# A change to a kernel

A Trainium2 kernel in raw Bass. Each change is traced through the code before it is run; then its result is given, and at the end why.

## The inputs

From the reference program:

~~~python
kernel_name = 'mk_macaron_d2_jaxref_r4_e44e8f'
~~~

The reference program's inputs, by name, type and shape:

~~~text
L0_attn_x: float32 [2, 2048, 256]
L0_attn_Wq: float32 [256, 256]
L0_attn_Wk: float32 [256, 256]
L0_attn_Wv: float32 [256, 256]
L0_attn_Wff: float32 [256, 256]
L0_attn_bff: float32 [256]
L0_ffn_gate_w: float32 [6, 256]
L0_ffn_gate_b: float32 [6]
L0_ffn_ew1: float32 [6, 256, 256]
L0_ffn_ew2: float32 [6, 256, 256]
L0_ffn_ew3: float32 [6, 256, 256]
L0_ffn_fc1: float32 [256, 256]
L0_ffn_fc2: float32 [256, 256]
L0_ffn_fc3: float32 [256, 256]
L1_attn_w_q: float32 [256, 256]
L1_attn_w_k: float32 [256, 256]
L1_attn_w_v: float32 [256, 256]
L1_attn_w_o: float32 [256, 256]
L1_attn_rel_emb: float32 [65, 16]
L1_ffn_wf: float32 [256, 256]
L1_ffn_uf: float32 [256, 256]
L1_ffn_bf: float32 [256]
L1_ffn_wi: float32 [256, 256]
L1_ffn_ui: float32 [256, 256]
L1_ffn_bi: float32 [256]
L1_ffn_wc: float32 [256, 256]
L1_ffn_uc: float32 [256, 256]
L1_ffn_bc: float32 [256]
L1_ffn_wo: float32 [256, 256]
L1_ffn_uo: float32 [256, 256]
L1_ffn_bo: float32 [256]
L1_ffn_in_c: float32 [256]
~~~

## The kernel

This version passes the check below. Parts that the changes do not touch are left out, as marked.

~~~python
from contextlib import ExitStack
import numpy as np
import concourse.bass as bass
from concourse import mybir
ALU = mybir.AluOpType
ACT = mybir.ActivationFunctionType
F32 = mybir.dt.float32
BF16 = mybir.dt.bfloat16
F32R = mybir.dt.float32r
AX_X = mybir.AxisListType.X
P = 128
D = 256
C = D // P
NB, S = 2, 2048
TOK = NB * S
TT = TOK // P
BLK = 512
TB = BLK // P
# ... lines 19 to 21 left out
H, DH = 16, 16
HC = P // DH
# ... lines 24 to 26 left out
        self.nc, self.io = nc, io
# ... lines 28 to 35 left out
        first = [n for n in nums if n - 1 not in nums]
        after = [n + 1 for n in nums if n + 1 not in nums]
# ... lines 38 to 47 left out
    def sb(name, shape, dt=F32):
        return ctx.enter_context(nc.sbuf_tensor(name, shape, dt))
    k.X = sb("X", [P, TT, D])
    k.xn = sb("xn", [P, 2, TB, D])
# ... lines 52 to 55 left out
    k.psum = ctx.enter_context(nc.psum_tensor("psum", [P, 8, BLK], F32))
# ... lines 57 to 59 left out
    def sb(name, shape):
        return ctx.enter_context(k.nc.sbuf_tensor(f"{name}{n}", shape, F32))
# ... lines 62 to 70 left out
        self.xn = sem("ln_xn")
# ... lines 72 to 113 left out
        for half in range(2):
            body(it * 2 + half, half, False)
    for half in range(2):
# ... lines 117 to 121 left out
        for half in range(2):
            body(it * 2 + half, half, False)
    for half in range(2):
# ... lines 125 to 127 left out
        for half in range(2):
            body(it * 2 + half, half, 2)
    for half in range(2):
        body(blocks - 2 + half, half, 1 - half)
def load_stage(k, ctx):
    nc, io = k.nc, k.io
# ... lines 134 to 146 left out
def moe_stage(k, ctx, run):
    nc, io = k.nc, k.io
    sem = lambda name: k.semaphore(f"moe{run}_{name}")
    with ExitStack() as local:
        def sb(name, shape, dt=F32):
            return local.enter_context(nc.sbuf_tensor(f"moe{run}_{name}", shape, dt))
        NW = 3 * C * D
# ... lines 154 to 176 left out
        s_w = sem("weights")
# ... lines 178 to 196 left out
        with nc.Block() as block:
            @block.sync
            def _(sp):
                sp.wait_ge(s_zero, 1)
                sp.dma_start(gwT[:, :, :], io["gwT"][:, :, :]).then_inc(s_w, 16)
                sp.dma_start(gb[:, :], io["gb"][:, :]).then_inc(s_w, 16)
                sp.dma_start(tie[:, :], io["tie"][:, :]).then_inc(s_w, 16)
                for e in range(E + 1):
# ... lines 205 to 212 stand in the diff
                ln.pool_rstd(pool, 0, 0)
                def blockwise(n, half, last):
# ... lines 215 to 223 left out
            def _(pe):
                def transpose(n, half, c):
                    if c == 0:
                        pe.wait_ge(ln.xn, n + 1)
# ... lines 228 to 331 left out
            def _(dve):
# ... lines 333 to 394 left out
                def split(e):
                    dve.wait_ge(w_hi, e + 1)
                    part = slice(e * NW, (e + 1) * NW)
# ... lines 398 to 400 left out
                dve.wait_ge(s_w, 16 * 3)
# ... lines 402 to 423 left out
NH = NB * H
KT = S // P
QB = S // BLK
REL = 32
BAND = REL + P
SKEW = BAND + 1
NEG = -1e18
GROUP = 4
VW = DH + 1
VP = 32
def batch(n):
    return n // (NBLK // NB)
def within(n):
    return n % (NBLK // NB)
# ... lines 438 to 444 stand in the diff
    k.RD = dram(k, "reciprocals", (NH, S))
# ... lines 446 to 461 stand in the diff
    with ExitStack() as local:
        def sb(name, shape, dt=F32):
            return local.enter_context(nc.sbuf_tensor(f"qkvc_{name}", shape, dt))
        NW = 3 * C * D
        HW = H // 2 * REL
# ... lines 467 to 471 left out
        cs = sb("rope", [P, 2, S])
# ... lines 473 to 476 left out
        hmask = sb("hmask", [P, HC])
# ... lines 478 to 482 left out
        s_w = sem("weights")
# ... lines 484 to 496 left out
        W_DMAS = 5
        with nc.Block() as block:
            @block.sync
            def _(sp):
                sp.dma_start(w_in[:, :], io["attn1_w"][:, 0:NW]).then_inc(s_w, 16)
                sp.dma_start(cs[:, :, :], io["rope"][:, :, :]).then_inc(s_w, 16)
                sp.dma_start(hmask[:, :], io["hmask"][:, :]).then_inc(s_w, 16)
                sp.dma_start(relt[:, :, :], io["relT"][:, :, :]).then_inc(s_w, 16)
                row = io["rel"][0:1, :].unsqueeze(1).to_broadcast([P, H, DH])
                sp.dma_start(rel0row[:, :, :], row).then_inc(s_w, 16)
                def store(n, u):
                    kind, e = u // 2, u % 2
                    sp.wait_ge(lo_ready, n * NU + u + 1)
                    dst = k.QC[kind][:, e, bass.ds(batch(n) * H, H), :, bass.ds(within(n) * BLK, BLK)]
                    sp.dma_start(dst.rearrange("t h p c -> (h p) t c"), parts[:, u, :, :].bitcast(F32)).then_inc(s_parts[u], 16)
                def store_rel(n, half):
                    sp.wait_ge(b_free, 2 + n * 2 + 2)
                    dst = k.TD[bass.ds(batch(n) * H, H), :, bass.ds(within(n) * TB, TB), :].rearrange("h p t j -> p h (t j)")
# ... lines 515 to 707 left out
PARTS_ROWS = 3 * DH
TILE_ROWS = 64
FULL_BANKS = 3
WIDE = 2 * BLK
# ... lines 712 to 715 left out
def qkv_full_stage(k, ctx, V):
    nc, io = k.nc, k.io
    sem = lambda name: k.semaphore(f"qkvf_{name}")
    with ExitStack() as local:
        def sb(name, shape, dt=F32):
            return local.enter_context(nc.sbuf_tensor(f"qkvf_{name}", shape, dt))
        NW = 3 * C * D
# ... lines 723 to 729 left out
        s_w = sem("weights")
# ... lines 731 to 743 left out
                def store(n, u):
                    kind, m = u // C, u % C
                    sp.wait_ge(lo_ready, CREDIT + n * NU + u + 1)
                    dst = k.QF[kind][:, bass.ds(batch(n) * D + m * P, P), bass.ds(within(n) * BLK, BLK)]
                    sp.dma_start(dst.rearrange("t p c -> p t c"), parts[:, u, :, :].bitcast(F32)).then_inc(s_parts[u], 16)
# ... lines 749 to 871 left out
def heads_full_stage(k, ctx, V):
    nc, io = k.nc, k.io
    sem = lambda name: k.semaphore(f"full_{name}")
    with ExitStack() as local:
        def sb(name, shape, dt=F32):
            return local.enter_context(nc.sbuf_tensor(f"full_{name}", shape, dt))
# ... lines 878 to 881 left out
        osb = sb("out", [P, 2, BLK])
        mx = sb("tops", [P, 2, KT, 2])
        mm = sb("top", [P, 2, KT])
        rows = sb("rows", [KT, 2, P], F32R)
# ... lines 886 to 899 left out
        pv_done = sem("pv_done")
# ... lines 901 to 906 left out
        o_free = sem("o_free")
        o_stored = [sem(f"o_stored{r}") for r in range(2)]
# ... lines 909 to 914 left out
        def segment(q, left):
            out = [(1, (q + 1) % 4, p) for p in range(AHEAD, SEG)] if left else []
            if left > 1:
                out += [(2, (q + 2) % 4, p) for p in range(AHEAD) if p != ROW_AT]
            return out
        ROW_KT = (SEG - AHEAD + ROW_AT) // 2 - 1
        with nc.Block() as block:
            @block.sync
            def _(sp):
                def load(i, q):
                    sp.wait_ge(pv_done, i * KT + KT)
                    row = bass.ds(i * DH, DH)
                    for base in (0, TILE_ROWS):
                        sp.dma_start(q_sb[base:base + 2 * DH, q, :].bitcast(F32), k.QF[0][0:2, row, :]).then_inc(qk_loaded[q], 16)
                        sp.dma_start(q_sb[base + 2 * DH:base + 3 * DH, q, :].bitcast(F32), k.QF[0][0, row, :]).then_inc(qk_loaded[q], 16)
                        sp.dma_start(k_sb[base:base + DH, q, :].bitcast(F32), k.QF[1][0, row, :]).then_inc(qk_loaded[q], 16)
                        sp.dma_start(k_sb[base + DH:base + 3 * DH, q, :].bitcast(F32), k.QF[1][0:2, row, :]).then_inc(qk_loaded[q], 16)
                def row_load(i, q):
                    sp.wait_ge(row_done, 1 + i + 1)
                    for base in (0, TILE_ROWS):
                        at = base + PARTS_ROWS
                        dst = q_sb[at:at + 1, q, :].bitcast(F32)
                        sp.dma_start(dst, rows[:, q % 2, :].bitcast(F32)).then_inc(row_loaded[q], 16)
                def store(j, r):
                    sp.wait_ge(o_free, 1 + j + 1)
                    for b in range(QB):
                        cols = slice(b * BLK, (b + 1) * BLK)
                        sp.dma_start(k.ND[bass.ds(j * DH, DH), cols], osb[32 * b:32 * b + DH, r, :]).then_inc(o_stored[r], 16)
                        sp.dma_start(k.DD[bass.ds(j, 1), cols], osb[32 * b + DH:32 * b + VW, r, :]).then_inc(o_stored[r], 16)
# ... lines 944 to 952 left out
                def body(i, q):
                    load(i + 3, (q + 3) % 4)
                    store(i - 1, (q + 1) % 2)
                    row_load(i + 1, (q + 1) % 4)
# ... lines 957 to 971 left out
                def body(i, q, left):
                    pool.wait_ge(pv_done, PVC + (i - 1) * KT)
                    src = V[:, bass.ds(i // H, 1), bass.ds(i % H, 1), :, :].rearrange("p a b t d -> p (a b t) d")
                    nc.gpsimd.tensor_copy(vh[:, q % 2, :, 0:DH], src).then_inc(vh_ready, 1)
# ... lines 976 to 1057 left out
                def exps(i, q, kt, units):
                    if units[0] == 0:
                        act.wait_ge(pv_done, PVC + i * KT + kt - 3)
                    for n in units:
                        u = kt * NQ + n
                        act.wait_ge(s_ready, i * NS + u + 1)
                        nc.scalar.activation(pT[:, kt % 4, n * BLK:(n + 1) * BLK], k.psum[:, bank(q, u), :],
                                             ACT.Exp).then_inc(p_ready, 1)
# ... lines 1066 to 1068 left out
                def out(i, r):
                    act.wait_ge(pv_done, PVC + (i + 1) * KT)
                    act.wait_ge(o_stored[r], 16 * (1 + 2 * QB * (i // 2)))
                    nc.scalar.copy(osb[:, r, :], k.psum[:, 7, :]).then_inc(o_free, 1)
                row(0, 0)
                exps(0, 0, 0, (0, 1, 2))
                def body(i, q, left):
                    exps(i, q, 0, (3,))
                    for kt in range(1, KT):
                        exps(i, q, kt, range(NQ))
                        if left and kt == ROW_KT + 1:
                            act.wait_ge(row_loaded[(q + 3) % 4], 32 * ((i + 3) // 4 + (q + 3) % 4 // 3))
                            row(i + 1, (q + 1) % 4)
                    if left:
                        exps(i + 1, (q + 1) % 4, 0, (0, 1, 2))
                    out(i, q % 2)
                full_heads_loop(act, body)
            @block.vector
            def _(dve):
# ... lines 1088 to 1113 left out
                def body(i, q, left):
                    for ahead, h, p in segment(q, left):
                        if p == 1 and ahead == 2:
                            top(i + 1, (q + 1) % 4)
                        far(i + ahead, h, p)
                    if left == 1:
                        top(i + 1, (q + 1) % 4)
                full_heads_loop(dve, body)
NSTEP = KT // 2
# ... lines 1123 to 1131 left out
def step_maxima(n):
    small, large = n, KT - 1 - n
    far = lambda t: max(t * P - REL, 0)
    first = min(far(large), WIDE)
# ... lines 1136 to 1138 left out
    at, second = 0, []
    for t, lo, hi, entry in rest:
        second.append((t, lo, hi, at, entry))
        at = BLK if hi - lo <= BLK else hi - lo
# ... lines 1143 to 1151 left out
def heads_causal_stage(k, ctx, V):
    nc, io = k.nc, k.io
    sem = lambda name: k.semaphore(f"causal_{name}")
    with ExitStack() as local:
        def sb(name, shape, dt=F32):
            return local.enter_context(nc.sbuf_tensor(f"causal_{name}", shape, dt))
        q_sb = sb("q", [P, 4, S], F32R)
        k_sb = sb("k", [P, 4, S], F32R)
# ... lines 1160 to 1174 stand in the diff
        SEG = NF + 1
        LOADS = 8
        PVC = 4 * NSTEP
        PC = NS
        UNITS = [step_units(n) for n in range(NSTEP)]
        MAXIMA = [u for n in range(NSTEP) for u in step_maxima(n)]
# ... lines 1181 to 1186 stand in the diff
        const = sem("const")
        s_ready = sem("s_ready")
        p_ready = sem("p_ready")
        pv_done = sem("pv_done")
# ... lines 1191 to 1193 left out
        mm_ready = sem("mm_ready")
        row_ready = sem("row_ready")
# ... lines 1196 to 1202 stand in the diff
            return 4 + (q + u) % FULL_BANKS
        def slot(q, p):
            return 2 * ((q * SEG + p) % 2)
        def far_of(p):
            return p if p < ROW_AT else p - 1
# ... lines 1208 to 1218 stand in the diff
                out += [(2, (q + 2) % 4, p) for p in range(LEAD) if p != ROW_AT]
            return out
        SIDE = (0, 1, 1, 0, 1)
        ROW_STEP = (SEG - LEAD + ROW_AT + 2) // 3 - 1
# ... lines 1223 to 1247 stand in the diff
                        at = base + PARTS_ROWS
                        dst = q_sb[at:at + 1, q, :].bitcast(F32)
# ... lines 1250 to 1292 stand in the diff
                for q in (2, 3):
                    nc.gpsimd.memset(k_sb[:, q, :].bitcast(F32), 1.0).then_inc(ones, 1)
                pool.wait_ge(const, 1)
                def gather(i, q):
                    pool.wait_ge(pv_done, PVC + (i - 1) * NSTEP)
                    src = V[:, bass.ds(i // H, 1), bass.ds(i % H, 1), :, :].rearrange("p a b t d -> p (a b t) d")
                    nc.gpsimd.tensor_copy(vh[:, q % 2, :, 0:DH], src).then_inc(vh_ready, 1)
                def store_band(i, n):
                    pool.wait_ge(m_free, 2 + i * NF + 3 * n + 3)
                    dst = k.PB[bass.DynSlice(i * KT + n, 2, KT - 1 - 2 * n), 0:P * BAND].rearrange("t (r c) -> r t c", c=BAND)
                    pool.dma_start(dst, band_pair(n)).then_inc(band_stored[n], 16)
                gather(0, 0)
                for p in range(SEG):
                    if p != ROW_AT and far_of(p) % 3 == 2:
                        store_band(0, far_of(p) // 3)
                for p in range(LEAD):
                    if p != ROW_AT and far_of(p) % 3 == 2:
                        store_band(1, far_of(p) // 3)
                def body(i, q, left):
                    if left:
                        gather(i + 1, (q + 1) % 4)
                    for ahead, h, p in segment(q, left):
                        if far_of(p) % 3 == 2:
                            store_band(i + ahead, far_of(p) // 3)
                full_heads_loop(pool, body)
                for n in range(NSTEP):
                    pool.wait_ge(band_stored[n], 16 * NH)
            @block.tensor
            def _(pe):
                def score(i, q, n, x):
# ... lines 1323 to 1333 left out
                    at = slice(base, base + PARTS_ROWS + 1)
# ... lines 1335 to 1339 left out
                def bias(q, n, x):
                    kt, lo, hi = UNITS[n][x]
                    b = bank(q, n * NU + x)
                    for t, diagonal in unit_bias(UNITS[n][x]):
                        at = (t - lo) * P
# ... lines 1345 to 1352 left out
                def weighted(i, q, n):
                    pe.wait_ge(p_ready, PC + i * NS + (n + 1) * NU)
                    if n == 0:
                        pe.wait_ge(vh_ready, i + 1)
                        pe.wait_ge(o_free, i + 1)
                    for kt in (n, KT - 1 - n):
                        for j in range(QB):
                            tiles = range(kt + (j - kt) % QB, KT, QB)
                            if not tiles:
                                continue
                            first = place(n, tiles[0], kt)
# ... lines 1364 to 1414 left out
                def body(i, q, left):
                    ring = segment(q, left)
                    for n in range(NSTEP):
# ... lines 1418 to 1421 left out
                        more = n + 1 < NSTEP or left
# ... lines 1423 to 1440 left out
            def _(act):
                act.sem_inc(p_ready, PC)
                act.sem_inc(o_free, 1)
                act.sem_inc(row_done, 1)
                def exps(i, q, n, units):
                    if units[0] == 0:
                        act.wait_ge(pv_done, PVC + i * NSTEP + n - 1)
                    for x in units:
                        u = n * NU + x
                        kt, lo, hi = UNITS[n][x]
                        first = place(n, lo, kt)
                        act.wait_ge(s_ready, i * NS + u + 1)
                        dst = pT[:, n % 2, first:first + hi - lo, :].rearrange("p t c -> p (t c)")
                        nc.scalar.activation(dst, k.psum[:, bank(q, u), 0:(hi - lo) * P], ACT.Exp).then_inc(p_ready, 1)
# ... lines 1455 to 1477 stand in the diff
                dve.sem_inc(pv_done, PVC)
                dve.sem_inc(m_free, 2)
                for q in (0, 1):
# ... lines 1481 to 1489 stand in the diff
                    kind, pieces = MAXIMA[u]
                    dve.wait_ge(m_ready, i * NF + u + 1)
# ... lines 1492 to 1494 left out
                            last = nc.vector.reduce_max(mx[:, r, t, entry:entry + 1], both[:, off:off + hi - lo], AX_X)
                    else:
# ... lines 1497 to 1505 stand in the diff
                                                                  bt[:, q, t, c0:BAND], 1.0, -3e38, ALU.add, ALU.max,
                                                                  mx[:, r, t, 2:3])
                    last.then_inc(m_free, 1)
                def tops(i, q, first=False):
# ... lines 1510 to 1513 left out
                    if not first:
# ... lines 1515 to 1534 stand in the diff
def alloc_big(k, ctx):
    n = k.scratch = k.scratch + 1
    k.big = ctx.enter_context(k.nc.sbuf_tensor(f"big{n}", [P, 19 * 1024], F32))
def full_attention(k, ctx):
    alloc_full_attention(k, ctx)
    with ExitStack() as local:
        V = local.enter_context(k.nc.sbuf_tensor("full_values", [P, NB, H, KT, DH], F32))
# ... lines 1542 to 1548 left out
def project_full_stage(k, ctx):
    nc, io = k.nc, k.io
    sem = lambda name: k.semaphore(f"proj0_{name}")
    big = k.big
    at = [0]
    def take(n):
        at[0] += n
        return big[:, at[0] - n:at[0]]
    w = take(C * D).rearrange("p (c f) -> p c f", c=C)
    num = take(2 * C * BLK).rearrange("p (r c n) -> p r c n", r=2, c=C)
    rd = take(2 * C * BLK).rearrange("p (r c n) -> p r c n", r=2, c=C)
# ... lines 1560 to 1580 stand in the diff
            sp.dma_start(k.RD.rearrange("i (b c) -> (i b) c", b=QB), rec).then_inc(s_rec, 16)
            sp.wait_ge(s_rec, 32)
            def load(n, half):
                sp.wait_ge(o_ready, (n + 1) * C)
                cols = bass.ds(within(n) * BLK, BLK)
# ... lines 1586 to 1592 stand in the diff
        @block.tensor
        def _(pe):
# ... lines 1595 to 1605 stand in the diff
                    for t2 in range(2):
                        t = 2 * pair + t2
                        for c in range(C):
                            last_mm = nc.tensor.matmul(k.psum[:, 4 + pair, t2 * D:(t2 + 1) * D],
# ... lines 1610 to 1614 left out
        def _(dve):
            dve.sem_inc(o_ready, 2 * C)
            dve.sem_inc(y_free, 2)
            dve.wait_ge(s_rec, 16)
# ... lines 1619 to 1630 stand in the diff
                                            ALU.add).then_inc(s_b, 1)
                    dve.wait_ge(s_b, n * 2 + pair + 1)
                    dve.wait_ge(y_ready, 4 + n * 2 + pair + 1)
                    nc.vector.tensor_tensor(tiles, k.psum[:, 4 + pair, :].rearrange("p (t n) -> p t n", t=2), tiles,
                                            ALU.add).then_inc(y_free, 1)
            looped(dve, NBLK, blockwise)
def project_causal_stage(k, ctx):
    nc, io = k.nc, k.io
    sem = lambda name: k.semaphore(f"proj1_{name}")
    with ExitStack() as local:
        def sb(name, shape, dt=F32):
            return local.enter_context(nc.sbuf_tensor(f"proj1_{name}", shape, dt))
        w = sb("w", [P, C, D])
        num = sb("num", [P, 2, C, BLK])
        rd = sb("recip", [P, 2, C, BLK])
        o = sb("o", [P, 2, C, BLK])
        sm = sb("sum", [P, C, BLK])
        rec = sb("rec", [P, BLK])
# ... lines 1649 to 1653 left out
        jmask = sb("jmask", [P, GROUP])
        dbig = sb("dbig", [P, GROUP, DH])
        s_w, s_rec, s_rc = sem("weights"), sem("recip_dma"), sem("recip")
        s_top = sem("tops")
        s_ld = [sem(f"loaded{r}") for r in range(2)]
# ... lines 1659 to 1664 left out
        o_ready = sem("o_ready")
        y_ready, y_free = sem("y_ready"), sem("y_free")
        W_DMAS = 3 + GROUP
# ... lines 1668 to 1674 stand in the diff
                def band(n, half):
                    sp.wait_ge(tp_ready, (n + 1) * TB)
                    for t in range(TB):
                        tile = bass.DynSlice(batch(n) * H * KT + within(n) * TB + t, H, KT)
                        src = k.PB[tile, 1:1 + P * SKEW].rearrange("h (r c) -> r h c", c=SKEW)[:, :, 0:REL]
                        sp.dma_start(wt[:, half, t, :].rearrange("p (h j) -> p h j", h=H), src).then_inc(s_wt[half], 16)
# ... lines 1681 to 1689 stand in the diff
                wv = io["attn1_w"].rearrange("p (k x) -> p k x", x=C * D)
                sp.dma_start(w[:, :, :].rearrange("p c f -> p (c f)"), wv[:, 3, :]).then_inc(s_w, 16)
                for g in range(GROUP):
                    sp.dma_start(rel[g * REL:(g + 1) * REL, :], io["rel"][1:1 + REL, :]).then_inc(s_w, 16)
                sp.dma_start(rel0[:, :], io["rel"][0:1, :].to_broadcast([P, DH])).then_inc(s_w, 16)
                sp.dma_start(jmask[:, :], io["jmask"][:, :]).then_inc(s_w, 16)
                sp.wait_ge(s_rc, 1)
                sp.dma_start(k.RD.rearrange("i (b c) -> (i b) c", b=QB), rec[:, :]).then_inc(s_rec, 16)
                sp.wait_ge(s_rec, 32)
                load(0, 0)
                band(1, 1)
                load(1, 1)
# ... lines 1702 to 1706 left out
            def _(pe):
                pe.sem_inc(tp_ready, 2 * TB)
                pe.wait_ge(s_w, 16 * W_DMAS)
# ... lines 1710 to 1726 left out
                def out(n, half):
                    pe.wait_ge(o_ready, 2 * C + (n + 1) * C)
                    for pair in range(2):
                        pe.wait_ge(y_free, n * 2 + pair + 1)
                        for t2 in range(2):
                            t = 2 * pair + t2
                            for c in range(C):
                                last = nc.tensor.matmul(k.psum[:, 4 + pair, t2 * D:(t2 + 1) * D],
                                                        o[:, half, c, t * P:(t + 1) * P], w[:, c, :],
                                                        start=(c == 0), stop=(c == C - 1))
                        last.then_inc(y_ready, 1)
# ... lines 1738 to 1749 left out
            def _(act):
# ... lines 1751 to 1754 left out
                def copy(n, t):
                    act.wait_ge(tp_ready, 2 * TB + n * TB + t + 1)
                    if t == 0:
                        act.wait_ge(ex_ready, 2 * C + (n - 1) * C)
                    nc.scalar.copy(wT[:, :, t * P:(t + 1) * P],
                                   k.psum[:, 6 + t % 2, :].rearrange("p (g n) -> p g n", n=P)).then_inc(tp_free, 1)
# ... lines 1761 to 1766 left out
                def blockwise(n, half, left):
                    for t in range(TB):
                        if left > 0:
                            copy(n + 1, t)
# ... lines 1771 to 1774 left out
            def _(dve):
                dve.sem_inc(o_ready, 2 * C)
                dve.sem_inc(y_free, 2)
                def lower(n, half):
                    dve.wait_ge(s_wt[half], 16 * TB * (n // 2 + 1))
                    for t in range(TB):
                        scores = wt[:, half, t, :].rearrange("p (h j) -> p h j", h=H)
# ... lines 1782 to 1788 stand in the diff
                    dve.wait_ge(y_ready, n * 2 + 2)
                    for c in range(C):
                        dve.wait_ge(sum_done, C + n * C + c + 1)
                        nc.vector.tensor_tensor(o[:, half, c, :], sm[:, c, :], rd[:, half, c, :], ALU.mult).then_inc(o_ready, 1)
                def update(n):
                    for pair in range(2):
                        tiles = k.X[:, bass.ds(n * TB + 2 * pair, 2), :]
                        dve.wait_ge(y_ready, 4 + n * 2 + pair + 1)
                        nc.vector.tensor_tensor(tiles, k.psum[:, 4 + pair, :].rearrange("p (t n) -> p t n", t=2), tiles,
# ... lines 1798 to 1801 left out
                dve.wait_ge(s_rec, 16)
                nc.vector.reciprocal(rec[:, :], rec[:, :]).then_inc(s_rc, 1)
                dve.wait_ge(s_w, 16 * W_DMAS)
                nc.vector.tensor_tensor(rel[:, :], rel[:, :], rel0[:, :], ALU.subtract).then_inc(s_rel, 1)
                dve.wait_ge(s_rel, 1)
                nc.vector.tensor_tensor(dbig[:, :, :], rel[:, :].unsqueeze(1).to_broadcast([P, GROUP, DH]),
                                        jmask[:, :].unsqueeze(2).to_broadcast([P, GROUP, DH]), ALU.mult).then_inc(s_rel, 1)
# ... lines 1809 to 1817 left out
def lstm_stage(k, ctx, run):
    nc, io = k.nc, k.io
    sem = lambda name: k.semaphore(f"lstm{run}_{name}")
    big = k.big
    at = [0]
    def take(n):
        at[0] += n
        return big[:, at[0] - n:at[0]]
# ... lines 1826 to 1841 left out
    s_w, s_b0 = sem("weights"), sem("b0")
# ... lines 1843 to 1847 left out
    o_ready = sem("o_ready")
# ... lines 1849 to 2003 left out
    nc, io = k.nc, k.io
# ... lines 2005 to 2025 left out
def causal_attention(k, ctx):
    with ExitStack() as local:
        V = local.enter_context(k.nc.sbuf_tensor("causal_values", [P, NB, H, KT, DH], F32))
# ... lines 2029 to 2033 left out
def lstm(run):
    def stage(k, ctx):
        with ExitStack() as local:
            alloc_scratch(k, local)
            lstm_stage(k, ctx, run)
    return stage
STAGES = [moe(0), full_attention, moe(1), lstm(0), causal_attention, lstm(1)]
def _tables():
    f = np.float32
    inv = (f(1.0) / f(10000.0) ** (np.arange(0, DH, 2, dtype=f) / f(DH))).astype(f)
    ang = np.outer(np.arange(S, dtype=f), inv).astype(f)
    cos, sin = np.cos(ang).astype(f), np.sin(ang).astype(f)
# ... lines 2046 to 2056 stand in the diff
    return np.ascontiguousarray(w.reshape(n, C, P, o).transpose(2, 0, 1, 3).reshape(P, n * C * o))
def kernel(**inputs):
# ... lines 2059 to 2086 left out
    maps, io = {}, {}
# ... lines 2088 to 2090 left out
        io[name] = nc.dram_tensor(f"in_{name}", v.shape, _mybir.dt.from_np(v.dtype), kind="ExternalInput").ap()
# ... lines 2092 to 2095 left out
~~~

## The check

Each version is built for the chip and then run in the instruction-level simulator with its race detector on. The run must end, and the outputs must be finite and agree with the reference within bounds. A version can fail by a data race, a semaphore race, a deadlock, NaN or inf, wrong values, a read of memory that it has not written, or a refusal by the build. The simulator fills memory that was never written with NaN and refuses most reads of bytes that still belong to an earlier tile. The race detector takes semaphore waits and drains, with what follows from them, as order. Queue order serves between TensorE's matmuls and transposes, except in the row-tile case below; on another engine it does not order a compute instruction's write after an earlier compute instruction's read, whatever the distance. It also counts as data races, when nothing orders them, two engines on one PSUM bank and 32-partition quadrant, reads included; two matmuls from different row tiles of one tiling mode into one bank and quadrant; and two Pool instructions in which different Q7 cores both read or both write the same 16 partitions, the cores being counted from each operand's start partition. A wait on an engine's compute instruction covers its earlier compute instructions. Most reads of SBUF or PSUM bytes last written under another tensor's name are refused, padding included.

## Change 1, to the kernel above

~~~diff
--- before.py
+++ after.py
@@ -205,8 +205,6 @@
                     if e >= 2:
                         sp.wait_ge(w_lo, e - 1)
                     sp.dma_start(w_in[:, e % 2, :], io["moe_w"][:, e * NW:(e + 1) * NW]).then_inc(s_in[e % 2], 16)
-                if run == 1:
-                    fill_bias_tiles(k, sp)
             @block.gpsimd
             def _(pool):
                 nc.gpsimd.memset(pT[:, :, :], 0.0).then_inc(s_zero, 1)
@@ -438,7 +436,8 @@
 def dram(k, name, shape, dt=F32):
     return k.nc.dram_tensor(name, shape, dt, kind="Internal").ap()
 HALF = DH // 2
-FILLS = 4
+BIAS_ROW = KT * BAND + 1
+PAIRS = 4
 def alloc_attention(k, ctx):
     k.ND = dram(k, "out_heads", (NH * DH, S))
     k.DD = dram(k, "denominators", (NH, S))
@@ -446,16 +445,9 @@
     k.QC = [dram(k, f"rot_parts{m}", (2, 2, NH, HALF, S)) for m in range(2)]
     k.MD = dram(k, "row_tops", (NH, P, KT))
     k.TD = dram(k, "rel_scores", (NH, P, KT, REL))
-    k.BB = dram(k, "bias_tiles", (NH * KT * P * SKEW + SKEW,))
+    k.BB = dram(k, "bias_tiles", (NH * P * BIAS_ROW + 1,))
+    k.OD = dram(k, "causal_heads", (NH, VW, S))
     k.PB = dram(k, "band_scores", (NH * KT, P * SKEW + 4))
-    k.filled = k.nc.alloc_semaphore(name="bias_filled")
-def fill_bias_tiles(k, sp):
-    n = NH // FILLS
-    for i in range(FILLS):
-        tiles = k.BB[0:NH * KT * P * SKEW].rearrange("(t x) -> t x", x=P * SKEW)
-        dst = tiles[i * n * KT:(i + 1) * n * KT, 0:P * BAND]
-        src = k.io["bias0"][0:1, :].to_broadcast([n * KT, P * BAND])
-        sp.dma_start(dst, src).then_inc(k.filled, 16)
 def qkv_causal_stage(k, ctx, V):
     nc, io = k.nc, k.io
     sem = lambda name: k.semaphore(f"qkvc_{name}")
@@ -1160,15 +1152,19 @@
         bt = sb("bias", [P, 4, KT, BAND])
         pT = sb("probs", [P, 2, KT + 1, P])
         vh = sb("vh", [P, 2, KT, VP])
-        osb = sb("out", [P, 2, BLK])
+        osb = sb("out", [P, BLK])
         mx = sb("tops", [P, 2, KT, 3])
         top = sb("top", [P, 2, KT])
         turn = sb("turn", [P, 2, NSTEP])
         mm = sb("top_short", [P, 2, KT], F32R)
         rows = sb("rows", [KT, 2, P], F32R)
         negI = sb("negident", [P, P])
-        tail = sb("band_tail", [P, 4, BAND])
-        head = k.xn[:, :, :, :].rearrange("p a b c -> p (a b c)")[:, 0:(KT - 4) * BAND].rearrange("p (t c) -> p t c", c=BAND)
+        HALF_ROW = KT // 2 * BAND
+        skew_rows = sb("skew_rows", [P, HALF_ROW + 1])
+        spare = k.xn[:, :, :, :].rearrange("p a b c -> p (a b c)")
+        bands = spare[:, 0:2 * PAIRS * BAND].rearrange("p (t c) -> p t c", c=BAND)
+        compact = spare[:, 2 * PAIRS * BAND:2 * PAIRS * BAND + KT * REL].rearrange("p (t j) -> p t j", j=REL)
+        mask = spare[:, 2 * PAIRS * BAND + KT * REL:(2 * PAIRS + 1) * BAND + KT * REL]
         NU = 5
         NS = NSTEP * NU
         NF = 3 * NSTEP
@@ -1181,6 +1177,11 @@
         assert all(len(u) == NU for u in UNITS)
         qk_loaded = [sem(f"qk_loaded{q}") for q in range(4)]
         bt_loaded = [sem(f"bt_loaded{q}") for q in range(4)]
+        mask_loaded = sem("mask_loaded")
+        edge_set = sem("edge_set")
+        mask_set = sem("mask_set")
+        rel_loaded = sem("rel_loaded")
+        spread_done = sem("spread_done")
         skewed = sem("skewed")
         row_loaded = [sem(f"row_loaded{q}") for q in range(4)]
         ones = sem("ones")
@@ -1196,7 +1197,7 @@
         row_done = sem("row_done")
         vh_ready = sem("vh_ready")
         o_free = sem("o_free")
-        o_stored = [sem(f"o_stored{r}") for r in range(2)]
+        o_stored = sem("o_stored")
         mm_stored = [sem(f"mm_stored{r}") for r in range(2)]
         band_stored = [sem(f"band_stored{n}") for n in range(NSTEP)]
         def bank(q, u):
@@ -1208,11 +1209,9 @@
         def place(n, t, kt):
             return t + 1 if kt == n else t - kt
         def band_tile(n, i):
-            o = 2 * n + i
-            return head[:, o, :] if o < KT - 4 else tail[:, o - (KT - 4), :]
+            return bands[:, 2 * (n % PAIRS) + i, :]
         def band_pair(n):
-            o = 2 * n
-            return head[:, o:o + 2, :] if o < KT - 4 else tail[:, o - (KT - 4):o - (KT - 4) + 2, :]
+            return bands[:, 2 * (n % PAIRS):2 * (n % PAIRS) + 2, :]
         def segment(q, left):
             out = [(1, (q + 1) % 4, p) for p in range(LEAD, SEG)] if left else []
             if left > 1:
@@ -1223,25 +1222,26 @@
         with nc.Block() as block:
             @block.sync
             def _(sp):
-                def skew(i):
-                    rows = k.BB[1:1 + NH * KT * P * SKEW].rearrange("(h t p c) -> h t p c", h=NH, t=KT, p=P)
-                    dst = rows[bass.ds(i, 1), :, :, 0:REL].rearrange("a t p j -> p (a t) j")
-                    src = k.TD[bass.ds(i, 1), :, :, :].rearrange("a p t j -> p (a t) j")
-                    sp.dma_start(dst, src).then_inc(skewed, 16)
-                def load(i, q, ahead=True):
-                    sp.wait_ge(pv_done, i * NSTEP + NSTEP)
+                def load_rel(i):
+                    if not isinstance(i, int) or i > 0:
+                        sp.wait_ge(spread_done, 2 * i)
+                    sp.dma_start(compact[:, :, :], k.TD[bass.ds(i, 1), :, :, :].rearrange("a p t j -> p (a t) j")).then_inc(rel_loaded, 16)
+                def skew(i, part):
+                    sp.wait_ge(spread_done, 2 * i + part + 1)
+                    lines = k.BB[1:1 + NH * P * BIAS_ROW].rearrange("(h p x) -> h p x", h=NH, p=P)
+                    dst = lines[bass.ds(i, 1), :, part * HALF_ROW:(part + 1) * HALF_ROW + part].rearrange("a p x -> (a p) x")
+                    sp.dma_start(dst, skew_rows[:, 0:HALF_ROW + part]).then_inc(skewed, 16)
+                def load_bias(i, q):
+                    heads = k.BB[0:NH * P * BIAS_ROW].rearrange("(h x) -> h x", h=NH)
+                    src = heads[bass.ds(i, 1), 0:P * KT * BAND].rearrange("a (r t c) -> (a r) t c", r=P, c=BAND)
+                    sp.dma_start(bt[:, q, :, :], src).then_inc(bt_loaded[q], 16)
+                def load(i, q):
                     head_rows = lambda part, x: k.QC[x][part, :, bass.ds(i, 1), :, :]
                     for base in (0, TILE_ROWS):
                         sp.dma_start(q_sb[base:base + 2 * DH, q, :].bitcast(F32), head_rows(slice(0, 2), 0)).then_inc(qk_loaded[q], 16)
                         sp.dma_start(q_sb[base + 2 * DH:base + 3 * DH, q, :].bitcast(F32), head_rows(0, 0)).then_inc(qk_loaded[q], 16)
                         sp.dma_start(k_sb[base:base + DH, q, :].bitcast(F32), head_rows(0, 1)).then_inc(qk_loaded[q], 16)
                         sp.dma_start(k_sb[base + DH:base + 3 * DH, q, :].bitcast(F32), head_rows(slice(0, 2), 1)).then_inc(qk_loaded[q], 16)
-                    sp.wait_ge(skewed, 16 * (i + 1))
-                    tiles = k.BB[0:NH * KT * P * SKEW].rearrange("(t x) -> t x", x=P * SKEW)
-                    src = tiles[bass.ds(i * KT, KT), 0:P * BAND]
-                    sp.dma_start(bt[:, q, :, :], src.rearrange("t (r c) -> r t c", c=BAND)).then_inc(bt_loaded[q], 16)
-                    if ahead:
-                        skew(i + 1)
                 def row_load(i, q):
                     sp.wait_ge(row_done, 1 + i + 1)
                     for base in (0, TILE_ROWS):
@@ -1250,43 +1250,74 @@
                         sp.dma_start(dst, rows[:, q % 2, :].bitcast(F32)).then_inc(row_loaded[q], 16)
                     sp.dma_start(k.MD[bass.ds(i, 1), :, :].rearrange("a p t -> (a p) t"),
                                  mm[:, q % 2, :].bitcast(F32)).then_inc(mm_stored[q % 2], 16)
-                def store(j, r):
+                def store(j):
                     sp.wait_ge(o_free, 1 + j + 1)
                     for b in range(QB):
-                        cols = lambda x: x.rearrange("r (b j n) -> r b j n", j=QB, n=P)[:, :, b, :]
-                        blocks = lambda x: x.rearrange("r (b n) -> r b n", n=P)
-                        sp.dma_start(cols(k.ND[bass.ds(j * DH, DH), :]), blocks(osb[32 * b:32 * b + DH, r, :])).then_inc(o_stored[r], 16)
-                        sp.dma_start(cols(k.DD[bass.ds(j, 1), :]), blocks(osb[32 * b + DH:32 * b + VW, r, :])).then_inc(o_stored[r], 16)
+                        dst = k.OD[bass.ds(j, 1), :, :].rearrange("a r (m b n) -> (a r) m b n", b=QB, n=P)[:, :, b, :]
+                        src = osb[32 * b:32 * b + VW, :].rearrange("r (m n) -> r m n", n=P)
+                        sp.dma_start(dst, src).then_inc(o_stored, 16)
+                sp.sem_inc(o_stored, 16 * QB)
                 for r in range(2):
-                    sp.sem_inc(o_stored[r], 16)
                     sp.sem_inc(mm_stored[r], 16)
                 sp.sem_inc(row_loaded[3], 32)
-                sp.wait_ge(k.filled, 16 * FILLS)
-                skew(0)
+                sp.dma_start(mask, io["bias0"][:, :]).then_inc(mask_loaded, 16)
+                load_rel(0)
+                sp.wait_ge(mask_loaded, 16)
+                sp.dma_start(k.BB[0:1].rearrange("(a x) -> a x", a=1), mask[0:1, 0:1]).then_inc(edge_set, 16)
                 sp.wait_ge(ones, 4)
-                for q in range(3):
-                    load(q, q)
+                load(0, 0)
+                skew(0, 0)
+                skew(0, 1)
+                load_rel(1)
+                load(1, 1)
+                sp.wait_ge(skewed, 32)
+                sp.wait_ge(edge_set, 16)
+                load_bias(0, 0)
+                skew(1, 0)
+                skew(1, 1)
+                load_rel(2)
+                load(2, 2)
+                sp.wait_ge(skewed, 64)
+                load_bias(1, 1)
+                skew(2, 0)
+                skew(2, 1)
+                load_rel(3)
+                sp.wait_ge(skewed, 96)
+                load_bias(2, 2)
                 row_load(0, 0)
                 load(3, 3)
+                skew(3, 0)
+                skew(3, 1)
+                load_rel(4)
+                sp.wait_ge(skewed, 128)
+                load_bias(3, 3)
+                skew(4, 0)
+                skew(4, 1)
+                load_rel(5)
                 row_load(1, 1)
-                def body(i, q):
-                    load(i + 3, (q + 3) % 4)
-                    store(i - 1, (q + 1) % 2)
-                    row_load(i + 1, (q + 1) % 4)
+                def body(i, q, left):
+                    if left > 2:
+                        sp.wait_ge(skewed, 32 * (i + 4))
+                        sp.wait_ge(pv_done, (i + 3) * NSTEP + NSTEP)
+                        load(i + 3, (q + 3) % 4)
+                        load_bias(i + 3, (q + 3) % 4)
+                    if left > 3:
+                        skew(i + 4, 0)
+                    store(i - 1)
+                    if left > 3:
+                        skew(i + 4, 1)
+                    if left > 4:
+                        load_rel(i + 5)
+                    if left:
+                        row_load(i + 1, (q + 1) % 4)
                 with sp.Fori(0, NH // 4 - 2) as it:
                     for q in (1, 2, 3, 4):
-                        body(it * 4 + q, q % 4)
-                for i in range(NH - 7, NH - 3):
-                    load(i + 3, (i + 3) % 4, i + 4 < NH)
-                    store(i - 1, (i - 1) % 2)
-                    row_load(i + 1, (i + 1) % 4)
-                for i in range(NH - 3, NH):
-                    store(i - 1, (i - 1) % 2)
-                    if i + 1 < NH:
-                        row_load(i + 1, (i + 1) % 4)
-                store(NH - 1, (NH - 1) % 2)
+                        body(it * 4 + q, q % 4, 5)
+                for i in range(NH - 7, NH):
+                    body(i, i % 4, NH - 1 - i)
+                store(NH - 1)
+                sp.wait_ge(o_stored, 16 * QB * (NH + 1))
                 for r in range(2):
-                    sp.wait_ge(o_stored[r], 16 * (1 + 2 * QB * NH // 2))
                     sp.wait_ge(mm_stored[r], 16 * (1 + NH // 2))
             @block.gpsimd
             def _(pool):
@@ -1455,23 +1486,23 @@
                 def row(i, q):
                     act.wait_ge(row_ready, i + 1)
                     nc.scalar.copy(rows[:, q % 2, :], k.psum[0:KT, slot((q + 1) % 4, ROW_AT), 0:P]).then_inc(row_done, 1)
-                def out(i, r):
+                def out(i):
                     act.wait_ge(pv_done, PVC + (i + 1) * NSTEP)
-                    act.wait_ge(o_stored[r], 16 * (1 + 2 * QB * (i // 2)))
-                    nc.scalar.copy(osb[:, r, :], k.psum[:, 7, :]).then_inc(o_free, 1)
+                    act.wait_ge(o_stored, 16 * QB * (i + 1))
+                    nc.scalar.copy(osb[:, :], k.psum[:, 7, :]).then_inc(o_free, 1)
                 row(0, 0)
                 exps(0, 0, 0, (0, 1, 2))
                 def body(i, q, left):
                     for n in range(NSTEP):
-                        exps(i, q, n, (3, 4))
                         if left and n == ROW_STEP + 1:
                             act.wait_ge(row_loaded[(q + 3) % 4], 32 * ((i + 3) // 4 + (q + 3) % 4 // 3))
                             row(i + 1, (q + 1) % 4)
+                        exps(i, q, n, (3, 4))
                         if n + 1 < NSTEP:
                             exps(i, q, n + 1, (0, 1, 2))
                     if left:
                         exps(i + 1, (q + 1) % 4, 0, (0, 1, 2))
-                    out(i, q % 2)
+                    out(i)
                 full_heads_loop(act, body)
             @block.vector
             def _(dve):
@@ -1481,9 +1512,12 @@
                     nc.vector.memset(k_sb[:, q, :].bitcast(F32), 1.0).then_inc(ones, 1)
                 nc.vector.memset(vh[:, :, :, DH + 1:VP], 0.0)
                 nc.vector.memset(vh[:, :, :, DH:DH + 1], 1.0).then_inc(const, 1)
-                nc.vector.memset(band_tile(0, 0)[:, 0:REL], NEG)
                 nc.vector.memset(mx[:, :, :, :], -3e38)
+                nc.vector.memset(skew_rows[:, HALF_ROW:HALF_ROW + 1], 0.0)
                 nc.vector.tensor_scalar(negI[:, :], k.ident[:, :], -1.0, None, ALU.mult).then_inc(const, 2)
+                dve.wait_ge(mask_loaded, 16)
+                wide = skew_rows[:, 0:HALF_ROW].rearrange("p (t c) -> p t c", c=BAND)
+                nc.vector.tensor_copy(wide, mask.unsqueeze(1).to_broadcast([P, KT // 2, BAND])).then_inc(mask_set, 1)
                 def far(i, q, p, first=False):
                     u = far_of(p)
                     r, b = q % 2, slot(q, p)
@@ -1497,9 +1531,14 @@
                         n = u // 3
                         if n == 0:
                             dve.wait_ge(bt_loaded[q], 16 * (i // 4 + 1))
-                        if not first:
-                            dve.wait_ge(band_stored[n], 16 * i)
-                        nc.vector.memset(turn[:, r, n:n + 1], 0.0)
+                        if n >= PAIRS:
+                            dve.wait_ge(band_stored[n - PAIRS], 16 * (i + 1))
+                        elif not first:
+                            dve.wait_ge(band_stored[n + PAIRS], 16 * i)
+                        if n == 0:
+                            nc.vector.memset(band_tile(0, 0)[:, 0:REL], NEG)
+                        else:
+                            nc.vector.memset(turn[:, r, n:n + 1], 0.0)
                         for side, t in enumerate(pieces):
                             c0 = 0 if t else REL
                             last = nc.vector.tensor_tensor_reduce(band_tile(n, side)[:, c0:BAND], k.psum[:, b + side, c0:BAND],
@@ -1515,20 +1554,39 @@
                         dve.wait_ge(row_done, i)
                     dve.wait_ge(mm_stored[r], 16 * (i // 2 + 1))
                     nc.vector.tensor_copy(mm[:, r, :], top[:, r, :]).then_inc(mm_ready, 1)
+                def spread(i, part):
+                    if part == 0:
+                        dve.wait_ge(rel_loaded, 16 * (i + 1))
+                    if not isinstance(i, int) or i + part > 0:
+                        dve.wait_ge(skewed, 16 * (2 * i + part))
+                    nc.vector.memset(skew_rows[:, HALF_ROW:HALF_ROW + 1], 0.0)
+                    wide = skew_rows[:, 0:HALF_ROW].rearrange("p (t c) -> p t c", c=BAND)
+                    tiles = slice(part * KT // 2, (part + 1) * KT // 2)
+                    nc.vector.tensor_copy(wide[:, :, 0:REL], compact[:, tiles, :]).then_inc(spread_done, 1)
+                dve.wait_ge(mask_set, 1)
+                spread(0, 0)
+                spread(0, 1)
                 dve.wait_ge(const, 3)
                 for p in range(SEG):
                     if p != ROW_AT:
                         far(0, 0, p, True)
+                    if p in (5, 9, 13, 17):
+                        spread(1 + p // 13, (p - 5) // 4 % 2)
+                spread(3, 0)
                 for p in range(LEAD):
                     if p == 1:
                         tops(0, 0, True)
                     if p != ROW_AT:
                         far(1, 1, p)
+                spread(3, 1)
                 def body(i, q, left):
-                    for ahead, h, p in segment(q, left):
+                    more = not isinstance(i, int) or i + 4 < NH
+                    for at, (ahead, h, p) in enumerate(segment(q, left)):
                         if p == 1 and ahead == 2:
                             tops(i + 1, (q + 1) % 4)
                         far(i + ahead, h, p)
+                        if at in (2, 8) and more:
+                            spread(i + 4, at // 8)
                     if left == 1:
                         tops(i + 1, (q + 1) % 4)
                 full_heads_loop(dve, body)
@@ -1560,21 +1618,19 @@
     o = take(2 * C * BLK).rearrange("p (r c n) -> p r c n", r=2, c=C)
     rec = take(BLK)
     bias = take(D)
-    spread = take(P)
     s_w, s_rec, s_rc = sem("weights"), sem("recip_dma"), sem("recip")
     s_ld = [sem(f"loaded{r}") for r in range(2)]
-    rb_ready = sem("rb_ready")
     o_ready = sem("o_ready")
     y_ready = sem("y_ready")
     y_free = sem("y_free")
     s_b = sem("bias_added")
-    W_DMAS = 3
+    W_DMAS = 2
+    LD = 16 * (1 + C)
     with nc.Block() as block:
         @block.sync
         def _(sp):
             wv = io["attn0_w"].rearrange("p (k x) -> p k x", x=C * D)
             sp.dma_start(big[:, 0:C * D], wv[:, 3, :]).then_inc(s_w, 16)
-            sp.dma_start(spread[0:HC, :], io["spread"][:, :]).then_inc(s_w, 16)
             sp.dma_start(bias, io["bff"][0:1, :].to_broadcast([P, D])).then_inc(s_w, 16)
             sp.dma_start(rec, k.DD.rearrange("i (b c) -> (i b) c", b=QB)).then_inc(s_rec, 16)
             sp.wait_ge(s_rc, 1)
@@ -1586,7 +1642,9 @@
                 src = k.ND[bass.ds(batch(n) * D, D), cols]
                 sp.dma_start(num[:, half, :, :], src.rearrange("(c p) n -> p c n", p=P)).then_inc(s_ld[half], 16)
                 src = k.RD[bass.ds(batch(n) * H, H), cols]
-                sp.dma_start(rd[0:HC, half, :, :], src.rearrange("(c h) n -> h c n", h=HC)).then_inc(s_ld[half], 16)
+                for c in range(C):
+                    every = src[c * HC:(c + 1) * HC, :].unsqueeze(1).to_broadcast([HC, DH, BLK])
+                    sp.dma_start(rd[:, half, c, :], every).then_inc(s_ld[half], 16)
             with sp.Fori(0, NBLK // 2) as it:
                 for half in range(2):
                     load(it * 2 + half, half)
@@ -1595,11 +1653,6 @@
             pe.sem_inc(y_ready, 4)
             pe.wait_ge(s_w, 16 * W_DMAS)
             def blockwise(n, half, last):
-                pe.wait_ge(s_ld[half], 32 * (n // 2 + 1))
-                for c in range(C):
-                    pe.wait_ge(o_ready, 2 * C + (n - 1) * C + c + 1)
-                    nc.tensor.matmul(k.psum[:, c, :], spread[0:HC, :], rd[0:HC, half, c, :],
-                                     start=True, stop=True).then_inc(rb_ready, 1)
                 pe.wait_ge(o_ready, 2 * C + (n + 1) * C)
                 for pair in range(2):
                     pe.wait_ge(y_free, n * 2 + pair + 1)
@@ -1619,12 +1672,11 @@
             nc.vector.reciprocal(rec, rec).then_inc(s_rc, 1)
             dve.wait_ge(s_w, 16 * W_DMAS)
             def blockwise(n, half, last):
-                dve.wait_ge(s_ld[half], 32 * (n // 2 + 1))
+                dve.wait_ge(s_ld[half], LD * (n // 2 + 1))
                 for c in range(C):
-                    dve.wait_ge(rb_ready, n * C + c + 1)
                     if c == 0:
                         dve.wait_ge(y_ready, 4 + (n - 1) * 2)
-                    nc.vector.tensor_tensor(o[:, half, c, :], k.psum[:, c, :], num[:, half, c, :], ALU.mult).then_inc(o_ready, 1)
+                    nc.vector.tensor_tensor(o[:, half, c, :], rd[:, half, c, :], num[:, half, c, :], ALU.mult).then_inc(o_ready, 1)
                 for pair in range(2):
                     tiles = k.X[:, bass.ds(n * TB + 2 * pair, 2), :]
                     nc.vector.tensor_tensor(tiles, tiles, bias.unsqueeze(1).to_broadcast([P, 2, D]),
@@ -1668,7 +1720,7 @@
         with nc.Block() as block:
             @block.sync
             def _(sp):
-                sp.dma_start(rec[:, :], k.DD.rearrange("i (b c) -> (i b) c", b=QB)).then_inc(s_rec, 16)
+                sp.dma_start(rec[:, :], k.OD[:, DH, :].rearrange("i (b c) -> i b c", b=QB)).then_inc(s_rec, 16)
                 for b in range(NB):
                     src = k.MD[b * H:(b + 1) * H, :, :].rearrange("h p t -> p h t")
                     sp.dma_start(tops[:, b * H:(b + 1) * H, :], src).then_inc(s_top, 16)
@@ -1681,9 +1733,9 @@
                 def load(n, half):
                     sp.wait_ge(o_ready, (n + 1) * C)
                     cols = bass.ds(within(n) * BLK, BLK)
-                    src = k.ND[bass.ds(batch(n) * D, D), cols]
-                    sp.dma_start(num[:, half, :, :], src.rearrange("(c p) n -> p c n", p=P)).then_inc(s_ld[half], 16)
                     for c in range(C):
+                        src = k.OD[bass.ds(batch(n) * H + c * HC, HC), 0:DH, cols]
+                        sp.dma_start(num[:, half, c, :], src).then_inc(s_ld[half], 16)
                         src = k.RD[bass.ds(batch(n) * H + c * HC, HC), cols].unsqueeze(1).to_broadcast([HC, DH, BLK])
                         sp.dma_start(rd[:, half, c, :], src).then_inc(s_ld[half], 16)
                 band(0, 0)
@@ -1782,7 +1834,7 @@
                         top = tops[:, bass.ds(batch(n) * H, H), bass.ds(within(n) * TB + t, 1)].to_broadcast([P, H, REL])
                         nc.vector.tensor_tensor(scores, scores, top, ALU.subtract).then_inc(lower_done, 1)
                 def combine(n, half):
-                    dve.wait_ge(s_ld[half], 48 * (n // 2 + 1))
+                    dve.wait_ge(s_ld[half], 64 * (n // 2 + 1))
                     for c in range(C):
                         dve.wait_ge(ex_ready, 2 * C + n * C + c + 1)
                         nc.vector.tensor_tensor(sm[:, c, :], k.psum[:, 2 + c, :], num[:, half, c, :], ALU.add).then_inc(sum_done, 1)
@@ -2046,11 +2098,10 @@
     pair = np.arange(P) % HALF
     rope = np.stack([cos.T[pair], sin.T[pair]], axis=1).astype(f)
     r, c = np.arange(P)[:, None], np.arange(BAND)[None, :]
-    mask = np.where(c - REL > r, f(NEG), f(0)).astype(f).reshape(1, P * BAND)
+    mask = np.where((c >= REL) & (c < BAND - 1 - r), f(NEG), f(0)).astype(f)
     hm = (np.arange(P)[:, None] // HALF % HC == np.arange(HC)[None, :]).astype(f)
-    spread = np.ascontiguousarray((np.arange(P)[None, :] // DH == np.arange(HC)[:, None]).astype(f))
     jm = (np.arange(P)[:, None] // REL == np.arange(GROUP)[None, :]).astype(f)
-    return {"rope": rope, "bias0": mask, "hmask": hm, "jmask": jm, "spread": spread}
+    return {"rope": rope, "bias0": mask, "hmask": hm, "jmask": jm}
 def _feature_major(ws):
     w = np.stack([np.asarray(x).T for x in ws])
     n, i, o = w.shape
~~~

### Trace

**Step 1. Hunks in order.**
- MoE run 1 no longer calls `fill_bias_tiles`; `k.filled` goes.
- `BIAS_ROW` = 16·160+1 = 2561 and `PAIRS` = 4 appear; `k.BB` shrinks to NH·128·2561+1; `k.OD` [32, 17, 2048] is new.
- In the causal heads, `osb` is a single buffer, `tail`/`head` become `bands`, `compact` and `mask` in `k.xn`, and `skew_rows` [P, 1281] is new. There are five new semaphores and one `o_stored`.
- SP is rewritten as `load_rel`, `skew` in halves, `load_bias`, `load`, `store`.
- ACT moves `row` ahead of `exps(i, q, n, (3, 4))`.
- DVE gains the mask fill, `spread` and band waits modulo 4.
- `project_full_stage` broadcasts reciprocals by DMA in place of a matmul; `project_causal_stage` reads `k.OD`; the tables change.

**Step 2. Does the new layout give the old bias?** Line p starts at 1+2561p and row r is read at 2560r. So tile t, column c of row r is line position t·160 + c−1−r.
- For c ≥ 1+r, j = c−1−r. With j < 32 it is rel; otherwise the mask needs j < 159−r, and j ≤ 158−r gives NEG. The old mask had NEG for c−32 > r, which is the same set.
- For c ≤ r the position falls in the tile before, column 159−r+c, which is ≥ 159−r, hence 0.
- At t = 0 with c < r it falls at the end of line r−1, column 160−(r−c) ≥ 159−(r−1), also 0. With c = r ≥ 1 it is the extra element 2560, the memset zero.
- Address 0 comes from the `edge_set` DMA, `mask[0,0]` = 0. For head h > 0, the first address is the last element of head h−1, part 1.

Values agree.

**Step 3. Is every byte of `k.BB` written before `load_bias`?** Part 0 writes 0..1279 and part 1 writes 1280..2560 of each line. The waits are 32, 64, 96, 128 in the prologue and `32 * (i + 4)` before `load_bias(i + 3)`, so all heads up to the one read are complete. Head 0 also waits `edge_set`. A concurrent skew of the next head starts at (i+1)·327808+1, past the read end at i·327808+327680.

**Step 4. Can `skewed`, `rel_loaded` or `spread_done` be met by mixed increments?** `spread(i, part)` waits `16 * (2 * i + part)`, so the previous skew has ended before `skew_rows` is rewritten. `skew(i, part)` waits `2 * i + part + 1`. Only one skew is in flight. `load_rel(i)` waits `2 * i`, after both spreads of head i−1 have read `compact`. DMA completion is full because, as the Trainium skill's DMA page says, only the whole 16 means landed. The memset precedes the incrementing `tensor_copy`, and that wait covers earlier instructions.

**Step 5. First writers in `k.xn`.** `bands` 0..1279, `compact` 1280..1791, `mask` 1792..1951 of 2048: in bounds and disjoint. `mask` is waited for on DVE and on SP. The wide fill is closed by `dve.wait_ge(mask_set, 1)`, and that also orders the earlier column memset.

**Step 6. Bands with four pairs.** Within head i, n = 4 waits `band_stored[0]` ≥ 16(i+1). For the next head, n = 0 waits `band_stored[4]` ≥ 16(i+1). The NEG memset of tile 0's first 32 columns now has to repeat, since pair 4 overwrites them; it does so after that wait, and `last.then_inc(m_free, 1)` covers it for the store. `turn` column 0 is no longer written. No printed line reads `turn`; `tops` is partly left out.

**Step 7. Does the prologue stall?** DVE: spread(0,0), then (0,1) needs skewed 16. SP gets there after `ones` 4. `load_rel(1)` needs 2; skewed 32 releases `load_bias(0)`, so far at u = 2 can run. p = 5, 9, 13, 17 give spreads (1,0), (1,1), (2,0), (2,1), matching SP's skews. spread(3,0) needs `load_rel(3)` and skewed 96, both ahead of `row_load(0, 0)`. `tops(0)` precedes spread(3,1), so row 0 can finish, SP passes `row_load(0, 0)`, and skew(3,0) provides the 112 that spread(3,1) wants. skew(4,·) draws on DVE body 0. No circle there.

**Step 8. Middle and last trips.** At body 10, DVE's spread(14,1) needs skew(14,0), which follows SP's wait for pv_done 14·NSTEP, heads 0..9 done. PE's end of head 9 needs DVE body 9 only. SP's `row_load(11)` comes after `load_rel(15)`, which waits 30, spread(14,1) at ring index 8, ahead of the row. The dynamic SP bodies are 1..24. In 25..31, `left` is 6..0: loads end at head 31 (body 28), skews at 31 (body 27), `load_rel` at 31 (body 26). DVE's `more` agrees if the dynamic part of `full_heads_loop` ends by 27; that helper is left out.

**Step 9. Reuse of bt, q and k slots.** `load_bias(i + 3)` overwrites head i−1's slot after pv_done PVC + i·NSTEP, as before. Dropping the wait for loads 0 to 3 loses nothing, since those slots are fresh and `ones` 4 covers the k memsets.

**Step 10. `osb` with one buffer.** out(i) waits 64(i+1): the initial 64 plus stores 0..i−1. The store of i waits `o_free` i+2. Only one batch of four is in flight, and the final wait is 64·33. store(i−1) in SP body i comes before `row_load(i+1)`, and ACT's out(i) comes after exps that need that row, so no circle arises. The destination keeps the m, b, n column order of the old one.

**Step 11. ACT's row moved.** At n = ROW_STEP+1, ACT now withholds exps (n,3),(n,4) until `row_ready`. With three score banks, PE can still issue units 3, 4 and the next 0, because exps (n,0..2) are done. A stall needs the row instruction to lie behind the following score. `ROW_STEP` is the step that completes the entries before the row, one step earlier than the wait, which suggests PE is already past it. The PE lines that place it are left out, so this is the least closed item.

**Step 12. Projections.** Full: one num DMA plus two rd DMAs make 48 = `LD`; W_DMAS is two and matches. `o` is rewritten after `y_ready` 4+(n−1)·2, and PE still waits `o_ready`. The removed `rb_ready` has no waiter left in the printed code. Causal: four DMAs make 64. `rec` takes [32,4,512] into [128,512], the same kind of regrouping as rd from [8,16,512] there. All 17 rows of `OD` are written, row 16 being the denominator.

**Step 13. Space.** `skew_rows` 5124 − `osb` 2048 − `tail` 2560 is +516 bytes. Listed: q and k 65536, bt 40960, pT 17408, vh 4096, X 32768, xn 8192, V 32768, small tensors 4288, `skew_rows` 5124, one ident 512: 211652 of about 208 KiB. That leaves about 1,200 for the few left-out globals, whose sizes are not visible.

**Step 14. Forecast.** No printed line yields a fault. The riskiest new access is the `load_bias` read of skewed DRAM, closed by `sp.wait_ge(skewed, 32 * (i + 4))`. Behind it stand the moved row on ACT (a hang, if any) and the tight SBUF. A pass is expected.

Verdict before the run: it passes the check (chance of passing: 77 in 100).

### Result

The version passed the check. It also gave the right result on a Trainium2 chip.

## Why change 1 passed

A near version produced NaN or inf:

~~~text
NonfiniteError: bias_tiles has 1 nan elements, 0.00030517578125%
~~~

From that version to this one (the hunks that bear on the fault; 7 others are left out):

~~~diff
--- before.py
+++ after.py
@@ -1179,4 +1179,5 @@
         bt_loaded = [sem(f"bt_loaded{q}") for q in range(4)]
         mask_loaded = sem("mask_loaded")
+        edge_set = sem("edge_set")
         mask_set = sem("mask_set")
         rel_loaded = sem("rel_loaded")
@@ -1264,4 +1263,6 @@
                 sp.dma_start(mask, io["bias0"][:, :]).then_inc(mask_loaded, 16)
                 load_rel(0)
+                sp.wait_ge(mask_loaded, 16)
+                sp.dma_start(k.BB[0:1].rearrange("(a x) -> a x", a=1), mask[0:1, 0:1]).then_inc(edge_set, 16)
                 sp.wait_ge(ones, 4)
                 load(0, 0)
@@ -1270,4 +1271,6 @@
                 load_rel(1)
                 load(1, 1)
+                sp.wait_ge(skewed, 32)
+                sp.wait_ge(edge_set, 16)
                 load_bias(0, 0)
                 skew(1, 0)
~~~

The easiest place to break is address 0 of `k.BB`. Every skewed line is written from `k.BB[1:1 + NH * P * BIAS_ROW]`, while `load_bias` reads `k.BB[0:NH * P * BIAS_ROW]`, one element earlier. For head h > 0 that first element is the zero that closes head h−1's last line. For head 0 no skew writes it.

The line that keeps it right is `sp.dma_start(k.BB[0:1].rearrange("(a x) -> a x", a=1), mask[0:1, 0:1]).then_inc(edge_set, 16)`. `mask[0,0]` is 0, because `c >= REL` fails. `sp.wait_ge(edge_set, 16)` then stands before `load_bias(0, 0)`.

The near version lacks this DMA and its semaphore. The hunk also shows `sp.wait_ge(skewed, 32)` before `load_bias(0, 0)`; it waits for the skews, and no skew writes element 0, so that wait is not what the message reports. Its message gives 1 NaN element, 0.00030517578125%, which is 1/327680. One head's read is 128·16·160 = 327680 elements, so the message fits exactly one unwritten element in one head's read. The message does not print the address; that it is element 0 of head 0 follows from the code.

The deciding rule is the check's: memory never written holds NaN. What a chip would read there is not run.

The remaining order rests on `skewed`: `sp.wait_ge(skewed, 32 * (i + 4))` precedes `load_bias(i + 3, (q + 3) % 4)`, and each `spread` after the first waits for the earlier skew before it rewrites `skew_rows`.

The trace in hindsight. The forecast was right. Step 2 decided it: it followed the addresses down to "Address 0 comes from the `edge_set` DMA", the very element that the near version left as NaN, and step 3 named the wait. The last step ranked the `skewed` wait as riskiest instead, which also holds, but the near run failed on the edge element.

The recounts agree: 2561, 327808, 48, 64·33, 516 and 211652.

Step 8 rested on the left-out `full_heads_loop`, step 11 on left-out PE lines and a guess about `ROW_STEP`, step 7 on the unseen `ROW_AT`, and step 13 on unseen globals. The pass settles the doubts about a hang on ACT and about SBUF space for this build.

To carry over. When a skewed DRAM layout is written from offset 1 and read back from offset 0, work out who writes the first and last element of the first head's read, and which wait puts that write before the read.
